# A change to a kernel

A Trainium2 kernel in Tile. Each change is traced through the code before it is run; then its result is given, and at the end why.

## The inputs

From the reference program:

~~~python
kernel_name = 'mk_xattn_ffn_d2_seqx_r4_0f458c'
~~~

The reference program's inputs, by name, type and shape:

~~~text
x: float32 [16, 512, 256]
ctx_1024: float32 [16, 1601, 256]
mask_BxS2_if1: int32 [16, 1601]
L0_xattn_q_w: float32 [256, 256]
L0_xattn_q_b: float32 [256]
L0_xattn_k_w: float32 [256, 256]
L0_xattn_k_b: float32 [256]
L0_xattn_v_w: float32 [256, 256]
L0_xattn_v_b: float32 [256]
L0_xattn_o_w: float32 [256, 256]
L0_xattn_o_b: float32 [256]
L0_ffn_wf: float32 [256, 256]
L0_ffn_uf: float32 [256, 256]
L0_ffn_bf: float32 [256]
L0_ffn_wi: float32 [256, 256]
L0_ffn_ui: float32 [256, 256]
L0_ffn_bi: float32 [256]
L0_ffn_wc: float32 [256, 256]
L0_ffn_uc: float32 [256, 256]
L0_ffn_bc: float32 [256]
L0_ffn_wo: float32 [256, 256]
L0_ffn_uo: float32 [256, 256]
L0_ffn_bo: float32 [256]
L0_ffn_in_c: float32 [256]
L1_xattn_W_q: float32 [256, 256]
L1_xattn_b_q: float32 [256]
L1_xattn_W_k: float32 [256, 256]
L1_xattn_b_k: float32 [256]
L1_xattn_W_v: float32 [256, 256]
L1_xattn_b_v: float32 [256]
L1_xattn_W_o: float32 [256, 256]
L1_xattn_b_o: float32 [256]
L1_ffn_Wg: float32 [8, 256]
L1_ffn_W1: float32 [8, 256, 1024]
L1_ffn_b1: float32 [8, 1024]
L1_ffn_W2: float32 [8, 1024, 256]
L1_ffn_b2: float32 [8, 256]
~~~

## The kernel

This version passes the check below. Parts that the changes do not touch are left out, as marked.

~~~python
import math
from contextlib import ExitStack
from types import SimpleNamespace
import numpy as np
import concourse.bass as bass
import concourse.tile as tile
from concourse import mybir
from concourse._compat import with_exitstack
from concourse.ap import dram_disjoint_views
F32 = mybir.dt.float32
F32R = mybir.dt.float32r
I32 = mybir.dt.int32
AF = mybir.ActivationFunctionType
ALU = mybir.AluOpType
AX = mybir.AxisListType
PSUM = bass.MemoryType.PSUM
DRAM = bass.MemoryType.DRAM
P = 128
D = 256
DS = D + 2
NOWHERE = 1 << 20
H = 16
HD = 16
NG = 4
S = 512
NQ = S // P
SK = 1601
SKP = 1604
NPT = 10
WIN = 64
BW = P + WIN
E = 8
HID = 1024
NEG = -1.0e30
EPS = 1e-5
BQ0, BK0, BV0, BQ1, BK1, BV1, BG, CIN, KROW, QROW, B1 = 0, 4, 8, 10, 12, 14, 16, 22, 24, 25, 26
NCOL = B1 + E * (HID // P)
RO0, RO1, RFO, RB2 = 0, 256, 512, 768
NROW = RB2 + E * D
C_ID, C_UT, C_IOTA = 0, 128, 256
NCST = C_IOTA + E
C_COS, C_SIN, C_BAND, C_CAP = 0, 512, 1024, 1216
NCST0 = C_CAP + BW
def _capacity(tokens):
    return int(round(2 * tokens * 1.05 / E))
@with_exitstack
def tile_kernel(ctx: ExitStack, tc: tile.TileContext, a, out):
    nc = tc.nc
    B = out.shape[0]
    T = B * S
    CAP = _capacity(T)
    NTE = -(-CAP // P)
    CAPP = NTE * P
    const = ctx.enter_context(tc.tile_pool(name="const", bufs=1))
    dram = ctx.enter_context(tc.tile_pool(name="dram", bufs=1, space=DRAM))
    cst = const.tile([P, NCST], F32)
# ... lines 57 to 60 left out
    cols = const.tile([P, NCOL], F32)
    nc.sync.dma_start(out=cols, in_=a["cols"])
    rows = const.tile([1, RB2], F32)
    nc.sync.dma_start(out=rows, in_=a["rows"][:, 0:RB2])
    ones = const.tile([P, P], F32)
    nc.vector.memset(ones, 1.0)
    mhalf = const.tile([P, NQ], F32)
    nc.vector.memset(mhalf, -0.5)
    one_row = ones[0:1, :]
    bg_half = const.tile([P, 4], F32)
    nc.vector.tensor_scalar_mul(bg_half, cols[:, BG : BG + 4], 0.5)
    cu = const.tile([P, NQ, D], F32)
    qscale = const.tile([P, B], F32)
    slots = dram.tile([E * CAPP, DS], F32)
    x1_d = [dram.tile([P, NQ, D], F32, name=f"x1_d{b}") for b in range(B)]
    xnT_d = [dram.tile([P, 2, S], F32, name=f"xnT_d{b}") for b in range(B)]
    x3_d = [dram.tile([P, NQ, D], F32, name=f"x3_d{b}") for b in range(B)]
    def layernorm_stats(pool, x_t, mo, qs):
        for q in qs:
            st = pool.tile([P, 6], F32, name="st")
            nc.vector.bn_stats(st, x_t[:, q, :])
            nc.vector.bn_aggr(mo[:, q, :], st)
    def normalize(pool, o, x_t, mo, engine=nc.gpsimd):
        nc.vector.tensor_scalar_add(mo[:, :, 1], mo[:, :, 1], EPS)
        rs = pool.tile([P, NQ], F32, name="rs")
        nc.gpsimd.tensor_tensor(rs, mo[:, :, 1], mhalf, ALU.pow)
        for q in range(NQ):
            engine.tensor_scalar(
                o[:, q, :], x_t[:, q, :], mo[:, q, 0:1], rs[:, q : q + 1], ALU.subtract, ALU.mult
            )
    def fold_bias(pool, ps, bo, b_v, w_o, b_o):
        bvb = pool.tile([P, 2, P], F32, name="bvb", bufs=1)
# ... lines 93 to 99 left out
        nc.tensor.matmul(
            ps[:, 0:D], lhsT=one_row, rhs=rows[:, b_o : b_o + D], start=False, stop=True
        )
        nc.vector.tensor_copy(bo, ps[:, 0:D])
    ks_d = [dram.tile([H // 2, P, SKP], F32, name=f"ks_d{i}") for i in range(2)]
    kd_d = [dram.tile([H // 2, P, SKP], F32, name=f"kd_d{i}") for i in range(2)]
    qs_d = [dram.tile([H // 2, P, S], F32, name=f"qs_d{i}") for i in range(2)]
    m_d = dram.tile([B, SKP], F32, name="m_d")
    kept = const.tile([P, 2, -(-SK // P), B // 2], F32)
    rcnt = const.tile([P, B], F32)
    first_weights = [const.tile([P, 2, D], F32, name=f"{n}_w") for n in ("wk1", "wfo", "wq1")]
    wk1, wfo, wq1 = first_weights
    parts = ((0, 402), (402, 402), (804, 400), (1204, 400))
    def stacked(t_d, m, r):
        return t_d[4 * m : 4 * m + 4].rearrange("p (h r d) n -> (p h) r d n", h=2, r=4)[:, r]
    def key_pieces(pool, bank, bufs, pieces=2):
        st = {}
        KN = SKP // pieces
        def split(x, name, n):
            hi = pool.tile([P, n], F32, name=f"{name}hi", bufs=bufs.get(name, 2))
            lo = pool.tile([P, n], F32, name=f"{name}lo", bufs=bufs.get(name, 2))
            nc.vector.tensor_single_scalar(
                hi.bitcast(I32), x.bitcast(I32), -4096, op=ALU.bitwise_and
            )
            nc.gpsimd.tensor_sub(lo, x, hi)
            return hi, lo
        def mask_rows(b):
            st[b, "keep"] = pool.tile([P, SKP], F32, name="keep", bufs=1)
            nc.sync.dma_start(out=st[b, "keep"], in_=m_d[b : b + 1, :].to_broadcast([P, SKP]))
        def load(b, m, i):
            c0, n = parts[i]
            ck = pool.tile([P, 2, bufs.get("ck", S)], F32, name="ck" if "ck" in bufs else "ctxT", bufs=1 if "ck" in bufs else 2)
            nc.sync.dma_start(out=ck[:, :, 0:n], in_=a["ctxT"][b, :, :, c0 : c0 + n])
            st[b, m, i] = ck
        def project(b, m, i):
            c0, n = parts[i]
            ck = st.pop((b, m, i))
            if i == 0:
                st[b, m, "k"] = pool.tile([P, P + SKP], F32, name="kc", bufs=bufs.get("kc", 2))
                nc.gpsimd.memset(st[b, m, "k"][:, 0:P], 0.0)
                st[b, m, "sum"] = pool.tile([P, 4], F32, name="ksum")
# ... lines 141 to 159 left out
        def mean(b, m):
            t = pool.tile([P, 1], F32, name="kmean")
            nc.vector.tensor_reduce(t, st.pop((b, m, "sum")), AX.X, ALU.add, negate=True)
            nc.vector.tensor_mul(t, t, rcnt[:, b : b + 1])
            st[b, m, "mean"] = t
        def part_of(h, o=0):
            return slice(o + h * KN, o + (h + 1) * KN)
        def fill(b, m, h):
            u = pool.tile([P, KN], F32, name="u", bufs=1)
            nc.gpsimd.tensor_scalar(
                u, st[b, "keep"][:, part_of(h)], 1.0, st[b, m, "mean"], ALU.subtract, ALU.mult
            )
            st[b, m, "u"] = u
        def add(b, m, h):
            k = st[b, m, "k"][:, part_of(h, P)]
            nc.vector.scalar_tensor_tensor(
                k, k, cols[:, BK1 + m : BK1 + m + 1], st.pop((b, m, "u")), ALU.add, ALU.add
            )
        def halve(b, m, h):
            st[b, m, h, "halves"] = split(st[b, m, "k"][:, part_of(h, P)], "k", KN)
        def store(b, m, h):
            hi, lo = st.pop((b, m, h, "halves"))
            for r, t in ((0, hi), (2, hi), (1, lo), (3, lo)):
                nc.sync.dma_start(out=stacked(ks_d[b % 2], m, r)[:, :, part_of(h)], in_=t)
        def differ(b, m, h):
            k = st[b, m, "k"]
            u = pool.tile([P, KN], F32, name="u", bufs=1)
            nc.gpsimd.tensor_sub(u, k[:, part_of(h, P)], k[:, part_of(h)])
            st[b, m, "u"] = u
        def halve_d(b, m, h):
            st[b, m, h, "halves"] = split(st.pop((b, m, "u")), "k", KN)
        def store_d(b, m, h):
            hi, lo = st.pop((b, m, h, "halves"))
            for r, t in ((0, hi), (2, hi), (1, lo), (3, lo)):
                nc.sync.dma_start(out=stacked(kd_d[b % 2], m, r)[:, :, part_of(h)], in_=t)
        return SimpleNamespace(
# ... lines 196 to 208 left out
    with ExitStack() as l0:
        wp = l0.enter_context(tc.tile_pool(name="w0", bufs=1))
        pool = l0.enter_context(tc.tile_pool(name="l0", bufs=2))
        psum = l0.enter_context(tc.tile_pool(name="ps0", bufs=1, space=PSUM))
        l0.enter_context(tc.manual_schedule())
        def bank():
            return psum.tile([P, S], F32, name="x", tag="x", bufs=2)
        def weight(name, shape):
            t = wp.tile(shape, F32, name=name)
            nc.sync.dma_start(out=t, in_=a[name])
            return t
        state = {}
        def load_x(b):
            x_t = pool.tile([P, NQ, D], F32, name="x_t")
            nc.sync.dma_start(out=x_t, in_=a["x"][b])
            state[b]["x"] = x_t
        def load(b):
            ctxT = pool.tile([P, 2, S], F32, name="ctxT")
            nc.sync.dma_start(out=ctxT, in_=a["ctxT"][b, :, :, 0:S])
            state[b] = {"ctx": ctxT}
            load_x(b)
# ... lines 230 to 238 left out
        bq_s = wp.tile([P, 4], F32)
        nc.vector.tensor_scalar_mul(bq_s, cols[:, BQ0 : BQ0 + 4], HD**-0.5)
        zero = pool.tile([P, S], F32, name="rot")
        nc.gpsimd.memset(zero, 0.0)
        fill = pool.tile([P, S], F32, name="r")
        nc.vector.tensor_copy(fill, cols[:, QROW : QROW + 1].to_broadcast([P, S]))
        k_d = [dram.tile([NG, P, S], F32, name=f"k_d{i}") for i in range(2)]
        q_d = [dram.tile([NG, P, S], F32, name=f"q_d{i}") for i in range(2)]
        raw_d = [dram.tile([NG, P, S], F32, name=f"raw_d{i}") for i in range(2)]
        rec_d = [dram.tile([H, S], F32, name=f"rec0_d{i}") for i in range(2)]
        nm_d = [dram.tile([HD, P], F32, name=f"nm0_d{i}") for i in range(NG)]
# ... lines 250 to 254 left out
        def load_first_weights():
            for w, name in zip(first_weights, ("wk1", "wfo", "wq1")):
                nc.sync.dma_start(out=w, in_=a[name])
        gates = weight("gates", [P, 6, 2, D])
        uo = weight("uo", [P, 2, D])
        b_out = wp.tile([P, D], F32)
# ... lines 261 to 263 left out
        bo = wp.tile([P, D], F32)
        flat = slots.rearrange("(p r) d -> p (r d)", p=P)
        empty = wp.tile([P, 2, DS], F32)
        nc.gpsimd.memset(empty, 0.0)
        nc.gpsimd.memset(empty[:, :, D + 1 : DS].bitcast(I32), NOWHERE)
        def clear(c):
            nc.sync.dma_start(
                out=flat[:, 2 * c * DS : 2 * (c + 1) * DS],
                in_=empty.rearrange("p r d -> p (r d)"),
            )
        NCH = -(-SK // P)
        n4 = 4 * B
        mask = {}
        def load_masks():
            n = n4
            mask_i = wp.tile([n, SKP // 4], I32)
# ... lines 280 to 282 left out
            by_chunk = wp.tile([nb * NCH, 2, P], I32)
# ... lines 284 to 295 left out
        def count_masks():
            n, mask_i = n4, mask["i"]
            keep = wp.tile([n, SKP // 4], F32)
# ... lines 299 to 301 left out
            count = wp.tile([n, 1], F32)
            nc.vector.tensor_reduce(count, keep, AX.X, ALU.add)
            own = wp.tile([n, B], F32)
            nc.vector.tensor_reduce(
                own, ident[0:n, 0:n].rearrange("p (b r) -> p b r", r=4), AX.X, ALU.add
            )
            dg = wp.tile([n, B], F32)
            nc.vector.tensor_scalar_mul(dg, own, count)
            mask["dg"] = dg
        def apply_masks():
            n, dg = n4, mask["dg"]
            ps = bank()
            nc.tensor.matmul(ps[:, 0:B], lhsT=ones[0:n, :], rhs=dg, start=True, stop=True)
            nc.vector.tensor_scalar(qscale, ps[:, 0:B], 1.0, HD**-0.5, ALU.min, ALU.mult)
            nc.vector.tensor_single_scalar(rcnt, ps[:, 0:B], 1.0, op=ALU.max)
            nc.vector.reciprocal(rcnt, rcnt)
            nb = B // 2
            none = wp.tile([P, B], F32)
            nc.vector.tensor_scalar(none, qscale, -(HD**0.5), 1.0, ALU.mult, ALU.add)
            kc = wp.tile([nb * NCH, 2, P], F32)
# ... lines 322 to 324 left out
            for i in range(2):
                t = tp[:, i * P : i * P + nb * NCH]
                nc.tensor.transpose(t, kc[:, i, :], ident[0 : nb * NCH, 0 : nb * NCH])
                nc.vector.tensor_tensor(
                    kept[:, i],
                    t.rearrange("p (c b) -> p c b", b=nb),
                    none[:, None, i * nb : (i + 1) * nb].to_broadcast([P, NCH, nb]),
                    ALU.max,
                )
        vts = [[wp.tile([P, 2, H, 32], F32, name=f"v0_{i}{c}") for c in range(2)] for i in range(2)]
# ... lines 335 to 338 left out
        def at(when, fn, *args):
            jobs.append((when, len(jobs), fn, args))
        def stats(b, p):
            if p == 0:
                state[b]["mo"] = pool.tile([P, NQ, 2], F32, name="mo")
            layernorm_stats(pool, state[b]["x"], state[b]["mo"], (2 * p, 2 * p + 1))
        def norm(b, engine=nc.gpsimd):
            x_n = pool.tile([P, NQ, D], F32, name="x_n", bufs=2)
            normalize(pool, x_n, state[b]["x"], state[b].pop("mo"), engine)
            state[b]["x_n"] = x_n
        def add_bias(b):
            x_t = state[b]["x"]
            nc.gpsimd.tensor_add(x_t, x_t, bo[:, None, :].to_broadcast([P, NQ, D]))
        def turn(key, b, k):
            if k == 0:
                state[b][key] = pool.tile([P, 2, S], F32, name=key, bufs=1)
            tp = bank()
            for q in range(NQ):
                nc.tensor.transpose(
                    tp[:, q * P : (q + 1) * P], state[b]["x_n"][:, q, k * P : (k + 1) * P], ident
                )
            nc.scalar.copy(state[b][key][:, k, :], tp)
        def project(b, what, m):
# ... lines 362 to 375 left out
            r = pool.tile([P, S], F32, name="r")
            nc.scalar.activation(r, ps, AF.Identity, bias=bias, scale=mult)
            rot = pool.tile([P, S], F32, name="rot")
# ... lines 379 to 387 left out
        def rope(b, what, m):
            r, rot = state[b].pop(("r", what, m))
            engine = nc.gpsimd if b else nc.vector
            engine.tensor_mul(r, r, cos)
            engine.tensor_mul(rot, rot, sin)
            engine.tensor_add(r, r, rot)
            t_d = (k_d if what == "k" else q_d)[b % 2]
            rows_d = t_d[2 * m : 2 * m + 2].rearrange("g (j s) n -> (g j) s n", s=32)
            for i in range(2):
                nc.sync.dma_start(
                    out=rows_d[:, 8 * i : 8 * i + 8, :], in_=r[64 * i : 64 * i + 64, :]
                )
        def slot(b, g):
            for what, t_d in (("k", k_d), ("q", q_d)):
                t = pool.tile([P, S], F32, name=f"{what}T", bufs=4)
                nc.sync.dma_start(out=t, in_=t_d[b % 2][g])
                state[b][what, g] = t
# ... lines 405 to 421 left out
        def head_tile():
            return psum.tile([P, 2, 256], F32, name="s", tag="s", bufs=5)
        def maxima(b, g, half):
            qT, kT = state[b]["q", g], state[b]["k", g]
            if half == 0:
                state[b]["nm", g] = pool.tile([P, HD], F32, name="nm")
            nm = state[b]["nm", g]
            sc = [head_tile() for j in range(4)]
            for i in range(2):
                q = 2 * half + i
                lo = WIN if q == 0 else 0
                for j in range(4):
                    r0 = 32 * j
                    nc.tensor.matmul(
                        sc[j][:, i, lo:BW],
                        lhsT=qT[r0 : r0 + 32, q * P : (q + 1) * P],
                        rhs=kT[r0 : r0 + 32, q * P - WIN + lo : (q + 1) * P],
                        start=True,
                        stop=True,
                    )
            for i in range(2):
                q = 2 * half + i
                lo = WIN if q == 0 else 0
                for j in range(4):
                    tmp = pool.tile([P, BW], F32, name="tmp")
                    nc.vector.tensor_tensor_reduce(
                        out=tmp[:, lo:],
                        in0=sc[j][:, i, lo:BW],
                        in1=band[:, lo:],
                        scale=1.0,
                        scalar=NEG,
                        op0=ALU.add,
                        op1=ALU.max,
                        accum_out=nm[:, 4 * j + q : 4 * j + q + 1],
                    )
        def shift(b, g):
            ps = bank()
            nc.tensor.matmul(
                ps[0:HD, 0:P], lhsT=state[b].pop(("nm", g)), rhs=ident, start=True, stop=True
            )
            nmT = pool.tile([HD, P], F32, name="nmT")
            nc.scalar.mul(nmT, ps[0:HD, 0:P], -1.0)
            nc.sync.dma_start(out=nm_d[g], in_=nmT)
            nc.sync.dma_start(
                out=state[b]["q", g][HD:P:32, :],
                in_=nm_d[g].rearrange("(j q) p -> j (q p)", j=4),
            )
        def width_of(c):
            return BW if c < NQ - 1 else P
        def scores(b, g, half):
            qT, kT = state[b]["q", g], state[b]["k", g]
            sc = [head_tile() for j in range(4)]
            for i in range(2):
                c = 2 * half + i
                w = width_of(c)
                for j in range(4):
                    r0 = 32 * j
                    nc.tensor.matmul(
                        sc[j][:, i, 0:w],
                        lhsT=kT[r0 : r0 + 32, c * P : (c + 1) * P],
                        rhs=qT[r0 : r0 + 32, c * P : c * P + w],
                        start=True,
                        stop=True,
                    )
            state[b]["pt", g, half] = []
            for j in range(4):
                pt = pool.tile([P, 2, BW], F32, name="pt", bufs=10)
                for i, w in ((slice(0, 2), BW),) if half == 0 else ((0, BW), (1, P)):
                    t, c = pt[:, i, 0:w], cap[:, 0:w]
                    if half == 0:
# ... lines 492 to 495 left out
        def values(b, g, half):
            if half == 0:
                state[b]["pv"] = psum.tile([P, S], F32, name="pv", tag="pv", bufs=1)
# ... lines 499 to 512 left out
            if half:
                raw = pool.tile([P, S], F32, name="raw")
                nc.scalar.copy(raw, pv)
                nc.sync.dma_start(out=raw_d[b % 2][g], in_=raw)
        RS = H * S // P
        def recip_a(b):
            den = pool.tile([P, RS], F32, name="den", bufs=1)
            rows_d = raw_d[b % 2].rearrange("g (j s) n -> (g j) s n", s=32)
            nc.sync.dma_start(
                out=den, in_=rows_d[:, HD, :].rearrange("h (r s) -> h r s", s=RS)
            )
            comp = pool.tile([P, 2, S], F32, name="comp", bufs=1)
            for m in range(2):
                nc.sync.dma_start(out=comp[:, m, :], in_=rows_d[8 * m : 8 * m + 8, 0:HD, :])
            state[b]["den"], state[b]["comp"] = den, comp
        def recip_b(b):
            den = state[b].pop("den")
            nc.vector.reciprocal(den, den)
            nc.sync.dma_start(
                out=rec_d[b % 2].rearrange("h (r s) -> h r s", s=RS), in_=den
            )
            rb = pool.tile([P, 2, S], F32, name="rb", bufs=1)
# ... lines 535 to 539 left out
            state[b]["rb"] = rb
        def divide(b):
            comp, rb = state[b]["comp"], state[b]["rb"]
            for m in range(2):
                nc.gpsimd.tensor_mul(comp[:, m, :], comp[:, m, :], rb[:, m, :])
        def out_proj(b, p):
# ... lines 546 to 557 left out
            po = pool.tile([P, 2 * D], F32, name="po")
# ... lines 559 to 561 left out
        def finish(b):
            nc.sync.dma_start(out=x1_d[b], in_=state[b]["x"])
            norm(b)
        def keep_xT(b):
            nc.sync.dma_start(out=xnT_d[b], in_=state[b]["x1T"])
        def gate(b, n, m):
            o = state[b].setdefault(
                ("o", n), pool.tile([P, 2, S], F32, name=f"gate{n}", bufs=1) if m == 0 else None
# ... lines 570 to 582 left out
            if n < 2:
                bias = bg_half[:, 2 * n + m : 2 * n + m + 1]
            else:
                bias = cols[:, BG + 4 + m : BG + 5 + m]
            nc.scalar.activation(o[:, m, :], ps, AF.Tanh, bias=bias, scale=0.5 if n < 2 else 1.0)
        def step(b, p):
            f, i_, g_ = (state[b]["o", n] for n in range(3))
            c = state["c"]
            if p == 0:
                nc.vector.scalar_tensor_tensor(f, f, 1.0, c, ALU.add, ALU.mult)
                return
            nc.vector.scalar_tensor_tensor(i_, i_, 1.0, g_, ALU.add, ALU.mult)
            nc.gpsimd.tensor_add(f, f, i_)
            c2 = pool.tile([P, 2, S], F32, name="c_t")
            nc.gpsimd.tensor_scalar_mul(c2, f, 0.5)
            state["c"] = c2
            del state[b]
        c_t = pool.tile([P, 2, S], F32, name="c_t")
# ... lines 601 to 606 left out
        for b in range(B):
            s0 = b * T0
            if b:
                at(s0 - 55 if b > 1 else -50, load, b)
            for m in range(2):
                at(s0 - 43 + 2 * m, project, b, "k", m)
                at(s0 - 41 + 3 * m, rope, b, "k", m)
                at(s0 - 39.5 + m, turn, "xT", b, m)
                at(s0 - 35 + 2 * m, project, b, "q", m)
                at(s0 - 33 + 2 * m, rope, b, "q", m)
                at(s0 - 19 + 2 * m, project_v, b, m)
            for p in range(2):
                at(s0 - 51 + 2 * p, stats, b, p)
            at(s0 - 48, norm, b, nc.gpsimd if b else nc.vector)
            for g in range(NG):
                at(s0 - 20 + 8 * g, slot, b, g)
                for half in range(2):
                    at(s0 - 14 + 8 * g + 4 * half, maxima, b, g, half)
                    at(s0 + 8 * g + 4 * half, scores, b, g, half)
                    at(s0 + 8 * g + 4 * half + 3.9, values, b, g, half)
                at(s0 - 8 + 8 * g, shift, b, g)
            s1 = s0 + T0
            last = b == B - 1
            at(s1 + 3, recip_a, b)
            at(s1 + 6, recip_b, b)
            at(s1 + 9.2, load_x, b)
            o = s1 + (10 if last else 13.5)
            at(o, divide, b)
            at(o + 1, add_bias, b)
            for p in range(2):
                at(o + 3.5 + 2 * p, out_proj, b, p)
                at(o + 5.5 + 2 * p, stats, b, p)
            at(o + 8.5, finish, b)
            for k in range(2):
                at(o + 13.5 + k, turn, "x1T", b, k)
            at(o + 16, keep_xT, b)
            o = s1 + (26 if last else 33)
            for n in range(3):
                for m in range(2):
                    at(o + 4 * n + 2 * m, gate, b, n, m)
            for i in range(2):
                at(o + 11 + 2 * i, step, b, i)
# ... lines 649 to 692 left out
                ps.rearrange("p (q d) -> p q d", q=2),
                b_out[:, None, :].to_broadcast([P, 2, D]),
            )
    with ExitStack() as l1:
        wp = l1.enter_context(tc.tile_pool(name="w1", bufs=1))
        psum = l1.enter_context(tc.tile_pool(name="ps1", bufs=1, space=PSUM))
        l1.enter_context(tc.manual_schedule())
        def bank():
            return psum.tile([P, S], F32, name="m", tag="m", bufs=3)
        def weight1(name, shape):
            t = wp.tile(shape, F32, name=name)
            nc.sync.dma_start(out=t, in_=a[name])
            return t
        wv1 = weight1("wv1", [P, 2, D])
        wo1 = weight1("wo1", [P, 2, D])
        wg = weight1("wg", [P, 2, E])
        bo = wp.tile([P, D], F32)
        hp = l1.enter_context(tc.tile_pool(name="held", bufs=1))
        pool = l1.enter_context(tc.tile_pool(name="l1", bufs=2))
        VW = HD + 1
        vts = [hp.tile([P, 2, H * VW + 16], F32, name=f"vt{i}") for i in range(7)]
        for t in vts:
            nc.gpsimd.memset(t, 0.0)
        NCH = -(-SK // P)
        PER = NG * NCH
        LEAD = 18
        negmax = hp.tile([P, NQ, P], F32)
        nc.vector.memset(negmax, 0.0)
        shift = hp.tile([P, S], F32)
        tokens = hp.tile([P, B, NQ], I32)
        nc.gpsimd.iota(tokens, pattern=[[S, B], [1, NQ]], base=0, channel_multiplier=NQ)
        seen = hp.tile([P, 2, E], F32)
        nc.vector.memset(seen, 0.0)
        jobs = []
        def at(when, fn, *args):
            jobs.append((when, len(jobs), fn, args))
        def kn_of(c):
            return min(P, SK - c * P)
        state = {b: {} for b in range(B)}
        def load_x(b):
            x_t = pool.tile([P, NQ, D], F32, name="x_t", bufs=1)
            nc.sync.dma_start(out=x_t, in_=x1_d[b])
            xnT = pool.tile([P, 2, S], F32, name="xnT", bufs=1)
            nc.sync.dma_start(out=xnT, in_=xnT_d[b])
            state[b].update(x=x_t, xnT=xnT)
        def hidden(b, p):
            x_t, xnT = state[b]["x"], state[b]["xnT"]
            ps = bank()
            for i in range(2):
                q = 2 * p + i
                for k in range(2):
                    nc.tensor.matmul(
                        ps[:, i * D : (i + 1) * D],
                        lhsT=xnT[:, k, q * P : (q + 1) * P],
                        rhs=wfo[:, k, :],
                        start=(k == 0),
                        stop=(k == 1),
                    )
            hs = pool.tile([P, 2 * D], F32, name="hs")
# ... lines 752 to 756 left out
        def stats(b, p):
            if p == 0:
                state[b]["mo"] = pool.tile([P, NQ, 2], F32, name="mo")
            layernorm_stats(pool, state[b]["x"], state[b]["mo"], (2 * p, 2 * p + 1))
        def norm(b, x_n):
            normalize(pool, x_n, state[b]["x"], state[b].pop("mo"))
            state[b]["x_n"] = x_n
        def norm2(b):
            x_t = state[b]["x"]
            norm(b, pool.tile([P, NQ, D], F32, name="x_n", bufs=1))
            nc.gpsimd.tensor_add(x_t, x_t, bo[:, None, :].to_broadcast([P, NQ, D]))
        def store_x3(b):
            nc.sync.dma_start(out=x3_d[b], in_=state[b]["x"])
        def turn(key, b, k):
            if k == 0:
                state[b][key] = pool.tile([P, 2, S], F32, name="xT", bufs=1)
            tp = bank()
            for q in range(NQ):
                nc.tensor.transpose(
                    tp[:, q * P : (q + 1) * P], state[b]["x_n"][:, q, k * P : (k + 1) * P], ident
                )
            nc.scalar.copy(state[b][key][:, k, :], tp)
        def project_q(b, m):
# ... lines 780 to 789 left out
            qc = pool.tile([P, S], F32, name="qc", bufs=1)
# ... lines 791 to 794 left out
        def store_q(b, m):
            hi, lo = state[b].pop(("qc", m))
            for r, t in ((0, hi), (1, hi), (2, lo), (3, lo)):
                nc.sync.dma_start(out=stacked(qs_d[b % 2], m, r), in_=t)
        keys = key_pieces(pool, bank, {})
        def load_v(b, p):
            c0 = 2 * p * P
            n = min(2 * P, SKP - c0)
            cv = pool.tile([P, 2, 2 * P], F32, name="cv", bufs=2)
            nc.sync.dma_start(out=cv[:, :, 0:n], in_=a["ctxT"][b, :, :, c0 : c0 + n])
            state[b]["cv", p] = cv
        def project_v(b, p):
            cv = state[b].pop(("cv", p))
            ps = bank()
            n = 0
# ... lines 810 to 831 left out
            )
        kst, qst, pms = {}, {}, {}
        def load_ks(b, p):
            kst[b, p] = pool.tile([P, SKP], F32R, name="ks", bufs=3)
            nc.sync.dma_start(out=kst[b, p].bitcast(F32), in_=ks_d[b % 2][p])
        def load_qs(b, g):
            qst[b, g] = pool.tile([P, 2, S], F32R, name="qs", bufs=3)
            nc.sync.dma_start(
                out=qst[b, g].bitcast(F32),
                in_=qs_d[b % 2][2 * g : 2 * g + 2].rearrange("h p n -> p h n"),
            )
        def max_pair(b, i):
            g, r = divmod(i, 32)
            jp, r = divmod(r, 16)
            q, part = divmod(r, 4)
            if i % 32 == 0:
                pms[b, g] = pool.tile([P, NQ, 4, 4], F32, name="pm")
            qs, ks = qst[b, g], kst[b, 2 * g + jp]
            k0, n = parts[part]
            scs = [bank() for jj in range(2)]
            for jj, sc in enumerate(scs):
                r0 = 64 * jj
                nc.tensor.matmul(
                    sc[:, 0:n],
                    lhsT=qs[r0 : r0 + 64, jp, q * P : (q + 1) * P],
                    rhs=ks[r0 : r0 + 64, k0 : k0 + n],
                    start=True,
                    stop=True,
                )
            for jj, sc in enumerate(scs):
                nc.vector.tensor_reduce(
                    pms[b, g][:, q, 2 * jp + jj, part : part + 1], sc[:, 0:n], AX.X, ALU.max
                )
        def shift_a(b, g):
            nc.vector.tensor_reduce(
                negmax[:, :, 0:P:32], pms.pop((b, g)), AX.X, ALU.max, negate=True
            )
        def shift_b(b, g):
            ps = bank()
            for q in range(NQ):
                nc.tensor.matmul(
                    ps[:, q * P : (q + 1) * P],
                    lhsT=negmax[:, q, :],
                    rhs=ident,
                    start=True,
                    stop=True,
                )
            nc.scalar.copy(shift, ps)
        kds = {}
        runs = ((0, 3), (3, 6), (6, 9), (9, 11), (11, NCH))
        def load_kd(b, g, i):
            c0, c1 = runs[i]
            n = min(c1 * P, SKP) - c0 * P
            t = pool.tile([P, 2, 3 * P], F32R, name="kd", bufs=4)
            nc.sync.dma_start(
                out=t.bitcast(F32)[:, :, 0:n],
                in_=kd_d[b % 2][2 * g : 2 * g + 2, :, c0 * P : c0 * P + n].rearrange(
                    "h p n -> p h n"
                ),
            )
            for c in range(c0, c1):
                kds[b, g, c] = t, (c - c0) * P
        RS = H * S // P
        def gather(b, g, pv):
            raw = pool.tile([P, S], F32, name="raw", bufs=1)
            nc.scalar.copy(raw, pv)
            nc.scalar.dma_start(out=raw_d[b % 2][g], in_=raw)
        def recip_a(b):
            den = pool.tile([P, RS], F32, name="den", bufs=1)
            rows_d = raw_d[b % 2].rearrange("g (j s) n -> (g j) s n", s=32)
            nc.sync.dma_start(out=den, in_=rows_d[:, HD, :].rearrange("h (r s) -> h r s", s=RS))
            comp = pool.tile([P, 2, S], F32, name="comp", bufs=1)
            for m in range(2):
                nc.sync.dma_start(out=comp[:, m, :], in_=rows_d[8 * m : 8 * m + 8, 0:HD, :])
            state[b]["den"], state[b]["comp"] = den, comp
            x_t = pool.tile([P, NQ, D], F32, name="x3_t", bufs=1)
            nc.sync.dma_start(out=x_t, in_=x3_d[b])
            state[b]["x"] = x_t
        def recip_b(b):
            den = state[b].pop("den")
            nc.vector.reciprocal(den, den)
            nc.sync.dma_start(out=rec_d[b % 2].rearrange("h (r s) -> h r s", s=RS), in_=den)
        def recip_c(b):
            rb = pool.tile([P, 2, S], F32, name="rb", bufs=1)
            for m in range(2):
                nc.sync.dma_start(
                    out=rb[:, m, :],
                    in_=rec_d[b % 2][8 * m : 8 * m + 8, None, :].to_broadcast([8, HD, S]),
                )
            state[b]["rb"] = rb
        def divide(b, m):
            comp, rb = state[b]["comp"], state[b]["rb"]
            nc.gpsimd.tensor_mul(comp[:, m, :], comp[:, m, :], rb[:, m, :])
        def out_proj(b, p):
            comp, x_t = state[b]["comp"], state[b]["x"]
            ps = bank()
# ... lines 928 to 939 left out
        def norm3(b):
            nc.sync.dma_start(out=out[b], in_=state[b]["x"])
            row = pool.tile([P, NQ, DS], F32, name="row", bufs=2)
            norm(b, row[:, :, 0:D])
            nc.gpsimd.tensor_copy(row[:, :, D + 1 : DS].bitcast(I32), tokens[:, b, :, None])
            state[b]["row"] = row
        def gate(b):
            x3T = state[b]["x3T"]
            ps = bank()
            for q in range(NQ):
                for k in range(2):
                    nc.tensor.matmul(
                        ps[:, q * E : (q + 1) * E],
                        lhsT=x3T[:, k, q * P : (q + 1) * P],
                        rhs=wg[:, k, :],
                        start=(k == 0),
                        stop=(k == 1),
                    )
            lg = pool.tile([P, NQ, E], F32, name="lg", bufs=1)
            nc.vector.tensor_copy(lg.rearrange("p q e -> p (q e)"), ps[:, 0 : NQ * E])
            red = pool.tile([P, NQ], F32, name="red", bufs=1)
            nc.vector.tensor_reduce(red, lg, AX.X, ALU.max)
            nc.vector.tensor_sub(lg, lg, wide(red))
            nc.scalar.activation(lg, lg, AF.Exp)
            state[b]["prob"], state[b]["red"] = lg, red
        def wide(t):
            return t[:, :, None].to_broadcast([P, NQ, E])
        io = iota_e[:, None, :].to_broadcast([P, NQ, E])
        def choose(b, ch):
            prob = state[b]["prob"]
            if ch == 0:
                red = state[b].pop("red")
                nc.vector.tensor_reduce(red, prob, AX.X, ALU.add)
                nc.vector.reciprocal(red, red)
                nc.vector.tensor_mul(prob, prob, wide(red))
                state[b]["top"] = pool.tile([P, 2, NQ], F32, name="top", bufs=2)
                state[b]["first"] = pool.tile([P, 2, NQ], F32, name="first", bufs=1)
                state[b]["hot"] = pool.tile([P, 2, NQ, E], F32, name="hot", bufs=1)
            tmp = pool.tile([P, NQ, E], F32, name="tmp", bufs=1)
            top, first, hot = (state[b][k][:, ch] for k in ("top", "first", "hot"))
            nc.vector.tensor_reduce(top, prob, AX.X, ALU.max)
            nc.vector.tensor_tensor(tmp, prob, wide(top), ALU.is_equal)
            nc.vector.tensor_mul(tmp, tmp, io)
            nc.vector.tensor_reduce(first, tmp, AX.X, ALU.min)
            nc.vector.tensor_tensor(hot, wide(first), io, ALU.is_equal)
            if ch == 0:
                nc.vector.scalar_tensor_tensor(prob, hot, -2.0, prob, ALU.mult, ALU.add)
        def count(b):
# ... lines 988 to 991 left out
            hot_f = hot.rearrange("p c q e -> p (c q e)")
            nc.tensor.matmul(ps[:, 0:n], lhsT=upper, rhs=hot_f, start=True, stop=False)
            for q in range(NQ - 1):
                nc.tensor.matmul(
                    before[:, :, q + 1 :, :],
                    lhsT=ones,
                    rhs=hot[:, :, q : q + 1, :].to_broadcast([P, 2, NQ - 1 - q, E]),
                    start=False,
                    stop=False,
                )
            nc.tensor.matmul(ps[:, n : 2 * n], lhsT=ones, rhs=hot_f, start=False, stop=True)
            counts = pool.tile([P, 2 * n], F32, name="counts", bufs=1)
            nc.vector.tensor_copy(counts, ps[:, 0 : 2 * n])
            state[b]["counts"] = counts
        def rank(b):
            ps, hot = state[b].pop("counts"), state[b].pop("hot")
            n = 2 * NQ * E
            before = ps[:, 0:n].rearrange("p (c q e) -> p c q e", c=2, q=NQ)
            now = pool.tile([P, 2, E], F32, name="now", bufs=1)
            nc.vector.tensor_reduce(
                now, ps[:, n : 2 * n].rearrange("p (c q e) -> p c e q", c=2, q=NQ), AX.X, ALU.add
            )
            nc.vector.tensor_add(now, now, seen)
            t4 = pool.tile([P, 2, NQ, E], F32, name="t4", bufs=1)
            pos = pool.tile([P, 2, NQ], F32, name="pos", bufs=1)
            nc.vector.tensor_add(t4, before, seen[:, :, None, :].to_broadcast([P, 2, NQ, E]))
            nc.vector.tensor_mul(t4, t4, hot)
            nc.vector.tensor_reduce(pos, t4, AX.X, ALU.add)
            t3 = pool.tile([P, NQ, E], F32, name="tmp", bufs=1)
            nc.vector.tensor_mul(t3, hot[:, 1], now[:, 0, None, :].to_broadcast([P, NQ, E]))
            nc.vector.tensor_copy(seen, now)
            state[b].update(pos=pos, beside=t3)
        def place(b):
            pos, first = state[b].pop("pos"), state[b].pop("first")
            room = pool.tile([P, 2, NQ], F32, name="room", bufs=1)
            nc.vector.tensor_copy(room[:, 0, :], pos[:, 0, :])
            nc.vector.tensor_reduce(room[:, 1, :], state[b].pop("beside"), AX.X, ALU.add)
            nc.vector.tensor_add(room[:, 1, :], room[:, 1, :], pos[:, 1, :])
            nc.vector.tensor_single_scalar(room, room, float(CAP), op=ALU.is_lt)
# ... lines 1031 to 1033 left out
            nc.vector.tensor_scalar(
                first, first, float(CAPP), float(E * CAPP - NOWHERE), ALU.mult, ALU.add
            )
            nc.vector.tensor_add(pos, pos, first)
            nc.vector.tensor_mul(pos, pos, room)
            put = pool.tile([P, 2, NQ], I32, name="put", bufs=2)
            nc.vector.tensor_single_scalar(put, pos, float(NOWHERE), op=ALU.add)
            state[b]["put"] = put
        def weigh(b, ch):
            row, top = state[b]["row"], state[b]["top"]
            nc.gpsimd.tensor_copy(row[:, :, D : D + 1], top[:, ch, :, None])
        views = dram_disjoint_views(slots, 2 * NQ)
        def dispatch(b, ch, q):
            i = ch * NQ + q
            nc.gpsimd.indirect_dma_start(
                out=slots[:, :] if i == 0 else views[i][:, :],
                out_offset=bass.IndirectOffsetOnAxis(ap=state[b]["put"][:, ch, q : q + 1], axis=0),
                in_=state[b]["row"][:, q, :],
                in_offset=None,
                bounds_check=E * CAPP - 1,
                oob_is_err=False,
            )
        probs, banks = {}, {}
        pvs = {}
        def score(b, g, c, jp):
            kn = kn_of(c)
            if c == 0 and jp == 0:
                banks[b, g] = [psum.tile([P, S], F32, name="e", tag="e", bufs=4) for j in range(4)]
                for j, sc in enumerate(banks[b, g]):
                    r0 = 32 * j
                    nc.tensor.matmul(
                        sc,
                        lhsT=ones[r0 : r0 + 32, :],
                        rhs=shift[r0 : r0 + 32, :],
                        start=True,
                        stop=True,
                    )
            kd, o = kds[b, g, c]
            scs = banks[b, g][2 * jp : 2 * jp + 2]
            for jj, sc in enumerate(scs):
                r0 = 64 * jj
                nc.tensor.matmul(
                    sc[0:kn, :],
                    lhsT=kd[r0 : r0 + 64, jp, o : o + kn],
                    rhs=qst[b, g][r0 : r0 + 64, jp, :],
                    start=False,
                    stop=True,
                    skip_group_check=True,
                )
            for jj, sc in enumerate(scs):
                pt = pool.tile([P, S], F32, name="pt", bufs=NPT)
                nc.scalar.activation(pt[0:kn, :], sc[0:kn, :], AF.Exp)
                probs[b, g, c, 2 * jp + jj] = pt
        def value(n, part):
            b, r = divmod(n, PER)
            g, c = divmod(r, NCH)
            kn = kn_of(c)
            first, last = c == 0 and part.start == 0, c == NCH - 1 and part.stop == S
            if first:
                pvs[b, g] = psum.tile([P, S], F32, name="pv", tag="pv", bufs=1)
            pv = pvs[b, g]
            for j in range(4):
                v0 = (4 * g + j) * VW
                nc.tensor.matmul(
                    pv[32 * j : 32 * j + 32, part],
                    lhsT=vts[c // 2][0:kn, c % 2, v0 : v0 + 32],
                    rhs=probs[b, g, c, j][0:kn, part],
                    start=first,
                    stop=last,
                )
            if last:
                gather(b, g, pvs.pop((b, g)))
        for b in range(B):
            s0 = b * PER
# ... lines 1108 to 1121 left out
                ),
            ):
                if b == 0:
                    continue
                for i in range(4):
                    at(s0 + os[i] - 5, keys.load, b, m, i)
                    at(s0 + os[i], keys.project, b, m, i)
                at(s0 + o[0], keys.mean, b, m)
                for h in range(2):
                    at(s0 + o[1 + 4 * h], keys.fill, b, m, h)
                    at(s0 + o[2 + 4 * h], keys.add, b, m, h)
                    at(s0 + o[3 + 4 * h], keys.halve, b, m, h)
                    at(s0 + o[4 + 4 * h], keys.store, b, m, h)
                    at(s0 + od[3 * h], keys.differ, b, m, h)
                    at(s0 + od[1 + 3 * h], keys.halve_d, b, m, h)
                    at(s0 + od[2 + 3 * h], keys.store_d, b, m, h)
            at(s0 - 71, load_x, b)
            for p, o in enumerate((-64, -62)):
                at(s0 + o, hidden, b, p)
            for p, o in enumerate((-57, -55)):
                at(s0 + o, stats, b, p)
            at(s0 - 55, norm2, b)
            at(s0 - 50, store_x3, b)
            for k, o in enumerate((-29, -27)):
                at(s0 + o, turn, "x2T", b, k)
            for m, o in enumerate((-25, -14)):
                at(s0 + o, project_q, b, m)
                at(s0 + o + 1, store_q, b, m)
            for p, o in enumerate((-8, -5, -3, -1, 3, 5, 8)):
                at(s0 + o - 5, load_v, b, p)
                at(s0 + o, project_v, b, p)
            for g in range(NG):
                first = s0 - LEAD + g * NCH
                at(first - 3, load_qs, b, g)
                at(first - 5, load_ks, b, 2 * g)
                at(first, load_ks, b, 2 * g + 1)
                last = first + NCH - 1
                at(last, shift_a, b, g)
                at(last + 1, shift_b, b, g)
                for i, (c, _) in enumerate(runs):
                    at(s0 + g * NCH + c - 6, load_kd, b, g, i)
            s1 = s0 + PER
            d = 2 if b < B - 1 else 0
            at(s1 + 2 + d, recip_a, b)
            at(s1 + 5 + d, recip_b, b)
            at(s1 + 6 + 1.5 * d, recip_c, b)
            for m in range(2):
                at(s1 + 8 + 1.5 * d, divide, b, m)
            for p, o in enumerate((10, 12)):
                at(s1 + o + 1.5 * d, out_proj, b, p)
            for p, o in enumerate((12, 14)):
                at(s1 + o + 1.5 * d, stats, b, p)
            at(s1 + 14 + 1.5 * d, norm3, b)
            for k, o in enumerate((18, 20)):
                at(s1 + o + 1.5 * d, turn, "x3T", b, k)
            at(s1 + 21 + 1.5 * d, gate, b)
            at(s1 + 23 + 1.5 * d, choose, b, 0)
            at(s1 + 25 + 1.5 * d, choose, b, 1)
            at(s1 + 34, count, b)
            at(s1 + 34, rank, b)
            at(s1 + 36, place, b)
            for ch in range(2):
                at(s1 + 36 + 9 * ch, weigh, b, ch)
                for q in range(NQ):
                    at(s1 + 37 + 9 * ch + 2 * q, dispatch, b, ch, q)
        at(-61.5, lambda: fold_bias(pool, bank(), bo, BV1, wo1, RO1))
        jobs.sort(key=lambda x: (x[0], x[1]))
        todo = iter(jobs)
        job = next(todo)
        for n in range(-84, B * PER + 60):
            bm, r = divmod(n + LEAD, PER)
            pairs = []
            if 0 <= bm < B and n + LEAD >= 0:
                g, s = divmod(r, NCH)
                i0 = 32 * g + 2 * s + s // 2
                pairs = list(range(i0, i0 + 2 + s % 2))
            live = 0 <= n < B * PER
            if live:
                b, r = divmod(n, PER)
                g, c = divmod(r, NCH)
                score(b, g, c, 0)
            three = len(pairs) == 3
            halves = [slice(0, S // 2), slice(S // 2, S)] if three else [slice(0, S)]
            if pairs:
                max_pair(bm, pairs[0])
            for i, part in enumerate(halves):
                if 1 <= n <= B * PER:
                    value(n - 1, part)
# ... lines 1210 to 1217 left out
    with ExitStack() as l2:
        pool = l2.enter_context(tc.tile_pool(name="moe", bufs=2))
        psum = l2.enter_context(tc.tile_pool(name="ps2", bufs=2, space=PSUM))
        l2.enter_context(tc.manual_schedule())
        NH = HID // P
        rows_o = out.rearrange("b p q d -> (b p q) d")
        olds = [pool.tile([P, 4, D], F32, name=f"old{i}", bufs=1) for i in range(2)]
# ... lines 1225 to 1232 left out
        def fetch(e):
            w1 = pool.tile([P, 2, HID], F32, name="w1")
            nc.sync.dma_start(out=w1, in_=a["w1"][e])
            w2 = pool.tile([P, NH, D], F32, name="w2")
            nc.sync.dma_start(out=w2, in_=a["w2"][e])
            b2 = pool.tile([P, D], F32, name="b2")
            nc.sync.dma_start(
                out=b2,
                in_=a["rows"][:, RB2 + e * D : RB2 + (e + 1) * D].to_broadcast([P, D]),
            )
            weights[e] = w1, w2, b2
        def load(i):
            e, t0, t1 = blocks[i]
            r0 = e * CAPP + t0 * P
            xe = pool.tile([P, 4, DS], F32, name="xe", bufs=3)
            nc.sync.dma_start(
                out=xe[:, 0 : t1 - t0, :],
                in_=slots[r0 : r0 + (t1 - t0) * P, :].rearrange("(t p) d -> p t d", p=P),
            )
            inputs[i] = xe
        def turn(i):
            e, t0, t1 = blocks[i]
            xeT = pool.tile([P, 2, 512], F32, name="xeT")
            n = (t1 - t0) * P
            for k in range(2):
                tp = psum.tile([P, 512], F32, name="tp", tag="tp")
                for t in range(t1 - t0):
                    nc.tensor.transpose(
                        tp[:, t * P : (t + 1) * P], inputs[i][:, t, k * P : (k + 1) * P], ident
                    )
                nc.vector.tensor_copy(xeT[:, k, 0:n], tp[:, 0:n])
            return xeT
        def token_of(i, t):
            return bass.IndirectOffsetOnAxis(
                ap=inputs[i][:, t, D + 1 : DS].bitcast(I32), axis=0
            )
        def hidden(i, xeT):
            e, t0, t1 = blocks[i]
            n = (t1 - t0) * P
            hT = pool.tile([P, NH, 512], F32, name="hT")
            for m in range(NH):
                ps = psum.tile([P, 512], F32, name="h", tag="h", bufs=3)
# ... lines 1275 to 1296 left out
        def output(i, hT):
            e, t0, t1 = blocks[i]
            for t in range(t1 - t0):
                ps = psum.tile([P, 512], F32, name="y", tag="y", bufs=3)
# ... lines 1301 to 1308 left out
                y_t = pool.tile([P, D], F32, name="y_t", bufs=4)
# ... lines 1310 to 1322 left out
        for i in range(2):
            load(i)
        xeT = turn(0)
        for i, (e, t0, t1) in enumerate(blocks):
            hT = hidden(i, xeT)
            if t0 == 0 and e + 1 < E:
# ... lines 1329 to 1331 left out
            if i + 1 < len(blocks):
                xeT = turn(i + 1)
            output(i, hT)
def _kparts(w):
    return np.ascontiguousarray(w.reshape(-1, P, w.shape[-1]).transpose(1, 0, 2))
def _columns(v):
    return v.reshape(-1, P).T
def _halves(v):
    return v.reshape(2, 8, 2, 8, *v.shape[1:]).swapaxes(1, 2).reshape(v.shape)
def _both(v):
    return np.concatenate([_columns(_halves(v)), _columns(_halves(v).reshape(4, -1)[[1, 0, 3, 2]])], 1)
def _constants():
# ... lines 1344 to 1352 left out
    c0[:, C_COS : C_COS + S] = np.tile(np.cos(ang), (P // 8, 1))
    c0[:, C_SIN : C_SIN + S] = np.tile(np.sin(ang), (P // 8, 1))
# ... lines 1355 to 1360 left out
def _layout(i):
    g = {k: np.asarray(v) for k, v in i.items()}
    f = np.float32
    B = g["x"].shape[0]
# ... lines 1365 to 1369 left out
    cols = np.concatenate(
        [
# ... lines 1372 to 1381 left out
            _columns(np.tile(np.eye(32, dtype=f)[HD + 1], 4)),
            _columns(np.tile(np.eye(32, dtype=f)[HD], 4)),
# ... lines 1384 to 1417 left out
def kernel(**inputs):
# ... lines 1419 to 1421 left out
    B = arrays["x"].shape[0]
    nc = bacc.Bacc("TRN2", target_bir_lowering=False, num_devices=1)
    aps = {
        k: nc.dram_tensor(f"in_{k}", v.shape, mybir.dt.from_np(v.dtype), kind="ExternalInput").ap()
        for k, v in arrays.items()
    }
    out = nc.dram_tensor("out", (B, P, NQ, D), F32, kind="ExternalOutput").ap()
# ... lines 1429 to 1434 left out
~~~

## The check

Each version is built for the chip and then run in the instruction-level simulator with its race detector on. The run must end, and the outputs must be finite and agree with the reference within bounds. A version can fail by a data race, a semaphore race, a deadlock, NaN or inf, wrong values, a read of memory that it has not written, or a refusal by the build. The simulator fills memory that was never written with NaN and refuses most reads of bytes that still belong to an earlier tile. Tile gives a tile its slot at its first write; tiles of one tag take their slots in the order in which the code first writes them, while other ready work may be reordered; a deadlock over slots is found when the kernel is built. The race detector takes semaphore waits and drains, with what follows from them, as order. Queue order serves between TensorE's matmuls and transposes, except in the row-tile case below; on another engine it does not order a compute instruction's write after an earlier compute instruction's read, whatever the distance. It also counts as data races, when nothing orders them, two engines on one PSUM bank and 32-partition quadrant, reads included; two matmuls from different row tiles of one tiling mode into one bank and quadrant; and two Pool instructions in which different Q7 cores both read or both write the same 16 partitions, the cores being counted from each operand's start partition. A wait on an engine's compute instruction covers its earlier compute instructions. Most reads of SBUF or PSUM bytes last written under another tensor's name are refused, padding included.

## Change 1, to the kernel above

~~~diff
--- before.py
+++ after.py
@@ -718,7 +718,9 @@
         LEAD = 18
         negmax = hp.tile([P, NQ, P], F32)
         nc.vector.memset(negmax, 0.0)
-        shift = hp.tile([P, S], F32)
+        shift = hp.tile([P, S], F32R)
+        ones_r = hp.tile([P, P], F32R)
+        nc.vector.memset(ones_r.bitcast(F32), 1.0)
         tokens = hp.tile([P, B, NQ], I32)
         nc.gpsimd.iota(tokens, pattern=[[S, B], [1, NQ]], base=0, channel_multiplier=NQ)
         seen = hp.tile([P, 2, E], F32)
@@ -863,9 +865,13 @@
                     pms[b, g][:, q, 2 * jp + jj, part : part + 1], sc[:, 0:n], AX.X, ALU.max
                 )
         def shift_a(b, g):
-            nc.vector.tensor_reduce(
-                negmax[:, :, 0:P:32], pms.pop((b, g)), AX.X, ALU.max, negate=True
-            )
+            nm = pool.tile([P, NQ, 4], F32, name="nm")
+            nc.vector.tensor_reduce(nm, pms.pop((b, g)), AX.X, ALU.max, negate=True)
+            hi, lo = negmax[:, :, 0:P:32], negmax[:, :, 1:P:32]
+            nc.vector.tensor_single_scalar(
+                hi.bitcast(I32), nm.bitcast(I32), -4096, op=ALU.bitwise_and
+            )
+            nc.vector.tensor_sub(lo, nm, hi)
         def shift_b(b, g):
             ps = bank()
             for q in range(NQ):
@@ -1063,7 +1069,7 @@
                     r0 = 32 * j
                     nc.tensor.matmul(
                         sc,
-                        lhsT=ones[r0 : r0 + 32, :],
+                        lhsT=ones_r[r0 : r0 + 32, :],
                         rhs=shift[r0 : r0 + 32, :],
                         start=True,
                         stop=True,
@@ -1147,36 +1153,35 @@
             for m, o in enumerate((-25, -14)):
                 at(s0 + o, project_q, b, m)
                 at(s0 + o + 1, store_q, b, m)
-            for p, o in enumerate((-8, -5, -3, -1, 3, 5, 8)):
+            for p, o in enumerate((-8, -6, -3, -1, 3, 5, 8)):
                 at(s0 + o - 5, load_v, b, p)
                 at(s0 + o, project_v, b, p)
             for g in range(NG):
                 first = s0 - LEAD + g * NCH
-                at(first - 3, load_qs, b, g)
-                at(first - 5, load_ks, b, 2 * g)
-                at(first, load_ks, b, 2 * g + 1)
+                at(first - (8 if g else 3), load_qs, b, g)
+                at(first - 6, load_ks, b, 2 * g)
+                at(first - 2, load_ks, b, 2 * g + 1)
                 last = first + NCH - 1
                 at(last, shift_a, b, g)
                 at(last + 1, shift_b, b, g)
                 for i, (c, _) in enumerate(runs):
                     at(s0 + g * NCH + c - 6, load_kd, b, g, i)
             s1 = s0 + PER
-            d = 2 if b < B - 1 else 0
-            at(s1 + 2 + d, recip_a, b)
-            at(s1 + 5 + d, recip_b, b)
-            at(s1 + 6 + 1.5 * d, recip_c, b)
+            at(s1 + 2, recip_a, b)
+            at(s1 + 5, recip_b, b)
+            at(s1 + 6, recip_c, b)
             for m in range(2):
-                at(s1 + 8 + 1.5 * d, divide, b, m)
+                at(s1 + 8, divide, b, m)
             for p, o in enumerate((10, 12)):
-                at(s1 + o + 1.5 * d, out_proj, b, p)
+                at(s1 + o, out_proj, b, p)
             for p, o in enumerate((12, 14)):
-                at(s1 + o + 1.5 * d, stats, b, p)
-            at(s1 + 14 + 1.5 * d, norm3, b)
+                at(s1 + o, stats, b, p)
+            at(s1 + 14, norm3, b)
             for k, o in enumerate((18, 20)):
-                at(s1 + o + 1.5 * d, turn, "x3T", b, k)
-            at(s1 + 21 + 1.5 * d, gate, b)
-            at(s1 + 23 + 1.5 * d, choose, b, 0)
-            at(s1 + 25 + 1.5 * d, choose, b, 1)
+                at(s1 + o, turn, "x3T", b, k)
+            at(s1 + 23, gate, b)
+            at(s1 + 25, choose, b, 0)
+            at(s1 + 27, choose, b, 1)
             at(s1 + 34, count, b)
             at(s1 + 34, rank, b)
             at(s1 + 36, place, b)
~~~

### Trace

1. The diff, hunk by hunk.
 - Setup: `shift` (held pool, [128,512]) turns from F32 to F32R. `ones_r` [128,128] F32R is new and is filled by a VectorE memset through a F32 view.
 - `shift_a`: new tile `nm` [128,4,4 heads] of pool `l1`, two slots. `negmax[:, :, 0:P:32]` gets the masked high part and `negmax[:, :, 1:P:32]` the rest.
 - `score`: the seed matmul takes `ones_r` in place of `ones`.
 - Schedule: the second offset of `project_v` goes from -5 to -6. `load_qs` moves to first-8 for g>0, and the `load_ks` jobs to first-6 and first-2.
 - Tail jobs: the delay `d` is gone. `gate` and `choose` are at 23, 25 and 27.

2. Are the new operands written before they are read? `ones_r` is written whole by `nc.vector.memset(ones_r.bitcast(F32), 1.0)` before any job. That is the same tile under a same-size view, as `kst[b, p].bitcast(F32)` does for a DMA. `shift` is written whole by `nc.scalar.copy(shift, ps)`, whose four matmuls fill columns 0-511. Both matmul operands are now F32R, so the types agree. Space grows by 512 B for `ones_r` and 2 x 64 B for `nm` before padding. The total cannot be formed from the printed lines.

3. What does `negmax` hold? `pms` is [P,4,4,4]; reducing X gives [P,4,4], the shape of `nm`. Slice 0:128:32 names columns 0, 32, 64, 96 and slice 1:128:32 names 1, 33, 65, 97, four each. All other columns keep the 0.0 of the memset. After the matmul with `ident`, partition 32j of `shift` is hi, 32j+1 is lo, and the other 30 rows are 0. The seed matmul sums rows 32j..32j+31 with ones, giving hi + lo = -max.

4. Does reduced precision damage the result? Mask -4096 clears 12 low bits, so hi keeps 11 stored mantissa bits, and `nm - hi` is exact. The kernel splits its F32R keys in this same way. Any small rounding of lo is seeded once per query and head at `c == 0 and jp == 0` and stays in the bank over all 13 chunks. It therefore multiplies the numerator and denominator of one softmax by the same factor, which the division removes. No wrong values follow.

5. Ordering inside `shift_a`: the subtraction reads `hi` just after a VectorE write. The Trainium skill's VectorE page says queue order does not make this safe without a wait. Tile records the read-after-write on `negmax` and supplies it. Both inputs start at partition 0, so the different-quadrant hang does not apply. The matmuls of the previous `shift_b` read `negmax` before these writes; that is a tracked dependence too.

6. The seed matmul: row tiles 0, 32, 64, 96 write banks j=0..3, one bank each. The following score matmuls have 64 rows, hence a different tiling mode. Row positions and banks are those of the old F32 seed. `start=True` sets the written-bits over 128 partitions x 512 columns, and the F32R scores with `start=False` add to it. No new bank conflict is seen.

7. Slots of `qs` (3). NCH=13, PER=52, first=s0-18+13g. The last reader of (b,g) is `score` at n=s0+13g+12.
 - g=0: load at s0-21; slot last read by (b-1,1) at s0-27.
 - g=1: load s0-13; (b-1,2) ends s0-14.
 - g=2: load s0; (b-1,3) ends s0-1.
 - g=3: load s0+13; (b,0) ends s0+12.
 The margin is a single trip. Could the partly omitted job loop run a job one trip early? `shift_a` at `last` needs the pairs issued in that very trip (s=12, i=30 and 31) and it works in the passing version, so a job is not run one trip early. The loads stay behind the last reads.

8. Do the earlier `qs` loads overtake their stores? `stacked(qs_d, m, r)` covers pairs 4m..4m+3. m=0 is stored at s0-24 and m=1 at s0-13. g=1 reads pairs 2 and 3 at s0-13, and g=2 reads pairs 4 and 5 at s0. Each store is issued first and Tile tracks the DRAM bytes.

9. Slots of `ks` (3). The pair counts give i0=2s+s//2: jp=0 is read in s=0..6 and jp=1 in s=6..12. With f=first of g=0, p=2 loads at f+7 over the previous p=7, which ended at f-1. p=3 loads at f+11 over p=0, ended at f+6. p=4 loads at f+20 over p=1, ended at f+12. Each load precedes its use by 6 trips (even) or 8 (odd). These close.

10. Do the `ks` loads still follow the `ks_d` stores? m=0 must be stored by s0-24 (before, s0-23) and m=1 by s0+2 (before, s0+3). The offsets `o` of `keys.store` are in the left-out lines 1108-1121. A store between the old and new points would leave stale keys. At an equal time the store wins, its `at` call being earlier in the loop. This stays open.

11. `cv` (2 slots): loads at -13,-11,-8,-6,-2,0,3 and projections at -8,-6,-3,-1,3,5,8. Load p=2 at -8 ties with projection p=0, whose job number is lower; so do p=3 with p=1 at -6 and p=6 with p=4 at 3. In the old order load p=3 at -6 came before projection p=1 at -5 and could only stall the queue, so the new order is easier. `vts[1]` is last read for batch b-1 at iteration s0-9 (chunk 3) and rewritten at s0-6, then first read for b at s0+3. Closed.

12. The tail. The last `gather` of a batch is issued at iteration s1 and `recip_a` at s1+2. Then come 5, 6, 8, `out_proj` 10 and 12, `stats` 12 and 14, and `norm3` 14. At ties `out_proj` and `stats` have the lower job numbers. `x3T` is turned at 18 and 20 and read by `gate` at 23. The single `xT` slot is next taken by `x2T` of b+2 at s0-29, which is s1+23, a tie. `gate` of b was appended two loop turns earlier, so it precedes. `x2T` of b+1 ends at s1-14, before s1+18. `choose` at 27 leaves `count` at 34 intact.

13. Weighing. The riskiest new access is `load_ks` at s0-24 against the unseen store offsets. The `qs` loads, one trip behind the last `score`, are closed by the `shift_a` timing and Tile's slot wait. The F32R seed is closed by the hi/lo columns. No printed line leads to a failure, so the forecast is a pass, with doubt left for the hidden offsets and for space.

Verdict before the run: it passes the check (chance of passing: 77 in 100).

### Result

The version passed the check.

## Why change 1 passed

A near version produced NaN or inf:

~~~text
NonfiniteError: qs_d0_127 has 131072 nan elements, 100%
~~~

From that version to this one:

~~~diff
--- before.py
+++ after.py
@@ -1159,5 +1159,5 @@
             for g in range(NG):
                 first = s0 - LEAD + g * NCH
-                at(first - 8, load_qs, b, g)
+                at(first - (8 if g else 3), load_qs, b, g)
                 at(first - 6, load_ks, b, 2 * g)
                 at(first - 2, load_ks, b, 2 * g + 1)
~~~

The easiest place to break is the new lead of `load_qs` over `store_q`. Jobs run in time order. `store_q` writes pairs 0 to 3 of `qs_d` at s0-25+1 = s0-24 and pairs 4 to 7 at s0-14+1 = s0-13. With first = s0-18+13g, `at(first - (8 if g else 3), load_qs, b, g)` gives:
- g=0: s0-21, reads pairs 0 and 1, three trips after their store.
- g=1: s0-13, pairs 2 and 3, stored at s0-24.
- g=2: s0, pairs 4 and 5, stored at s0-13.
- g=3: s0+13, pairs 6 and 7, likewise.

The near version used `first - 8` for every g, so g=0 loaded at s0-26, two trips before the store. For b=0 no store into `qs_d[0]` had been written in the code yet. The message names `qs_d0_127` with 131072 nan elements, which is 2 x 128 x 512, exactly the two pairs that one load reads.

The deciding rule comes from the code and the message: Tile orders a read after writes already traced, and cannot make it wait for a store that the code writes later. From b=2 on the same early load would pick up the queries of batch b-2 (not run).

The other conditions hold too: `ones_r` and `shift` are written whole, and each `qs` load follows the last `score` on its slot.

On a chip. No chip run of this version is shown, and a pass in the simulator leaves that open.

The trace in hindsight. The forecast was right. Step 8 decided it, with stores at s0-24 and s0-13, together with step 7, which puts the g=0 load at s0-21. Step 8 checks only g=1 and g=2 by number, so the exemption of g=0 is never named as the guard, and the last step ranks `load_ks` as riskier. Step 10 rested on the left-out offsets of `keys.store`; the pass shows that no `load_ks` overtook its store to visible effect in this run. Step 7's claim about when jobs run was inferred, because the inner job loop is partly left out. The space doubt of step 2 is settled by the build.

To carry over. When loads through a DRAM scratch tile are moved earlier in a hand-written job schedule, compute for every group, the first above all, the time of the store that feeds it. Dependency tracking orders a load only behind stores that the code has already written.
